# A change to a kernel

A Trainium2 kernel in raw Bass for eight cores. Each change is traced through the code before it is run; then its result is given, and at the end why.

## The inputs

The reference program's inputs, by name, type and shape, before any split over the cores:

~~~text
L0_attn_x: float32 [8, 2048, 1024]
L0_attn_w_in: float32 [2048, 1024]
L0_attn_w_conv: float32 [1024, 1, 4]
L0_attn_b_conv: float32 [1024]
L0_attn_w_gates: float32 [2048, 1024]
L0_attn_b_gates: float32 [2048]
L0_attn_forget_base: float32 [1024]
L0_attn_w_out: float32 [1024, 1024]
L0_ffn_sel_w: float32 [8192, 1024]
L0_ffn_sel_b: float32 [8192]
L0_ffn_comp_w: float32 [8, 1024, 1024]
L0_ffn_comp_b: float32 [8, 1024]
~~~

## The kernel

This version passes the check below. Parts that the changes do not touch are left out, as marked.

~~~python
import numpy as np
import concourse.bass as bass
import concourse.mybir as mybir
from contextlib import ExitStack
from concourse.bass_utils import run_bass_kernel_spmd
F32 = mybir.dt.float32
F32R = mybir.dt.float32r
U8 = mybir.dt.uint8
AF = mybir.ActivationFunctionType
OP = mybir.AluOpType
P = 128
D = 1024
KC = 8
T = 2048
TT = 512
NT = 4
EPS = 1e-5
S = 128.0
C_FB = 0
C_BCONV = 8
C_WCONV = 16
C_BGF = 48
C_BGI = 56
C_SELB = 64
C_CMPB = 128
C_EPS = 192
C_ONEP = 193
VW = 194
NW = 3
NB = 4
NE = 3
NS = 21
PRE = 3
UNITS = []
for _kind, _ms, _tiles in (("xa", range(8), (0,)), ("gate", range(4), (0,)),
                           ("gate", range(4, 8), (0, 1)), ("gate", range(4), (1, 2)),
# ... lines 37 to 40 left out
U_SC = len(UNITS)
# ... lines 42 to 46 left out
U_W2, U_W3 = [0, 0], [0, 0]
for _h in range(2):
    U_W2[_h] = len(UNITS)
# ... lines 50 to 52 left out
    U_W3[_h] = len(UNITS)
    for _m in range(8):
        UNITS.append(("out", _h, _m, (2 * _h, 2 * _h + 1), 160 + _m))
NU = len(UNITS)
WROWS = 168
GROUPS = []
GEND = []
# ... lines 60 to 63 left out
GBEG = [0] + GEND[:-1]
G_SC = GBEG[U_SC]
BANK = []
for _g, (_u, _t) in enumerate(GROUPS):
    BANK.append(_g % (4 if _u < U_SC else 8 if _u < U_W2[0] else 6))
PREV = []
# ... lines 70 to 72 left out
FIRST = {}
# ... lines 74 to 76 left out
EV = {}
# ... lines 78 to 80 left out
NEV = len(EV)
CONV = [(_t, _k) for _t in range(NT) for _k in range(8)]
def build():
    nc = bass.Bass("TRN2", target_bir_lowering=False, dynamic_dma_scratch_size=1024)
    xT = nc.dram_tensor("xT", [D, T], F32, kind="ExternalInput").ap()
    wall = nc.dram_tensor("wall", [WROWS * P, D], F32, kind="ExternalInput").ap()
    vecs_d = nc.dram_tensor("vecs", [P, VW], F32, kind="ExternalInput").ap()
    outT = nc.dram_tensor("outT", [D, T], F32, kind="ExternalOutput").ap()
    xaD = nc.dram_tensor("xaD", [D, T], F32).ap()
    ggD = nc.dram_tensor("ggD", [D, T], F32).ap()
    pcD = nc.dram_tensor("pcD", [D, T], F32).ap()
    gD = nc.dram_tensor("gD", [D, T], F32).ap()
    es = ExitStack()
    with es:
        def sb(n, s, d=F32):
            return es.enter_context(nc.sbuf_tensor(n, s, d))
        def sem(n):
            return es.enter_context(nc.semaphore(n))
        w32 = [sb(f"w32_{i}", [P, D]) for i in range(NW)]
        w0 = sb("w0", [P, D])
# ... lines 101 to 103 left out
        q2 = [sb(f"q2_{i}", [P, 8 * TT], F32R) for i in range(NT)]
        sm = sb("sm", [P, NS * TT])
        msk = sb("msk", [P, NT * TT], U8)
# ... lines 107 to 113 left out
        pg = [es.enter_context(nc.psum_tensor(f"pg{i}", [P, TT], F32))
              for i in range(8)]
        def slot(s):
            return sm[:, s * TT:(s + 1) * TT]
        def HB(c):
            return slot(c % 16)
        def EVS(e):
            return slot(16 + e % NE)
        def SQ(k):
            return slot(19 + k % 2)
        S1S, S2S = w0[:, 0:TT], w0[:, TT:2 * TT]
        S1P, S2P = pg[4][:, :], pg[5][:, :]
        def XS(c):
            return pg[6 + c % 2][:, :]
        def XL(c):
            lo = 14 * TT + 768 * (c % 2)
            return sm[:, lo:lo + 515]
        def PC(c):
            return slot(8 + c % 2)
        def M(t):
            return slot(t)
        def ACC(t):
            return slot(4 + t)
        def GST(q):
            return slot(12 + q % 2)
        def MSK(t):
            return msk[:, t * TT:(t + 1) * TT]
        def PCL(t, k):
            if t == 0:
                return slot((8, 9, 10, 11, 14, 15, 16, 17)[k])
            j = (8 * (t - 1) + k) % 3
            return slot(20) if j == 0 else w0[:, (j - 1) * TT:j * TT]
        def SF(j):
            return slot(j)
        def SI(j):
            return slot(4 + j)
        def AL(j):
            return slot(8 + j)
        def Z(j):
            return slot(12 + j)
        def GG(r):
            return slot(16 + r % 2)
        def XC(r):
            return slot(18 + r % 2)
        def OG(q):
            return slot(q % 8)
        def OX(q):
            return slot(8 + q % 8)
        d_w = [sem(f"d_w{i}") for i in range(NW)]
        d_wz, d_vec = sem("d_wz"), sem("d_vec")
        d_hb = [sem(f"d_hb{i}") for i in range(16)]
        d_ev = [sem(f"d_ev{i}") for i in range(NE)]
        d_xl = [sem("d_xl0"), sem("d_xl1")]
        d_pcs = [sem("d_pcs0"), sem("d_pcs1")]
        d_gs = [sem("d_gs0"), sem("d_gs1")]
        d_pca = sem("d_pca")
        d_pc = [sem(f"d_pc{i}") for i in range(3)]
        d_gg = [sem("d_gg0"), sem("d_gg1")]
        d_xc = [sem("d_xc0"), sem("d_xc1")]
        d_g = [sem(f"d_g{i}") for i in range(8)]
        d_x = [sem(f"d_x{i}") for i in range(8)]
        d_out = [sem(f"d_out{i}") for i in range(8)]
        mm, t_ln = sem("mm"), sem("t_ln")
        a_init, a_b1 = sem("a_init"), sem("a_b1")
        a_s0, a_sq, a_sc, a_m2 = sem("a_s0"), sem("a_sq"), sem("a_sc"), sem("a_m2")
# ... lines 179 to 182 left out
        p_init, p_df, p_b2 = sem("p_init"), sem("p_df"), sem("p_b2")
# ... lines 184 to 186 left out
        v_mk, v_mx, v_acc = sem("v_mk"), sem("v_mx"), sem("v_acc")
        v_xc = sem("v_xc")
        v_ut, v_u, v_scan, v_hc = sem("v_ut"), sem("v_u"), sem("v_scan"), sem("v_hc")
        v_y, v_y1, v_y2 = sem("v_y"), sem("v_y1"), sem("v_y2")
        v_o1, v_o2 = sem("v_o1"), sem("v_o2")
        block = es.enter_context(nc.Block())
        def cols(t_, k):
            return t_[:, k * TT:(k + 1) * TT]
        def f32(ap):
            return ap.bitcast(F32)
        def rows(d, k, lo, hi):
            return d[k * P:(k + 1) * P, lo:hi]
# ... lines 199 to 214 left out
        def _(sync):
            def load_w(u):
                if u >= NU:
                    return
                if u >= NW:
                    sync.wait_ge(p_b2, u - NW + 1)
                row = UNITS[u][4]
                sync.dma_start(out=w32[u % NW][:, :],
                               in_=wall[row * P:(row + 1) * P, :]).then_inc(d_w[u % NW], 16)
                if UNITS[u][0] == "cmp" and UNITS[u][2] == 0:
                    i = UNITS[u][1]
                    if i == 0:
                        sync.wait_ge(t_ln, 2 * NT)
                    else:
                        sync.wait_ge(p_df, 7 * i)
                    row = 16 + 16 * i + 1
                    sync.dma_start(out=w0[:, :],
                                   in_=wall[row * P:(row + 1) * P, :]).then_inc(d_wz, 16)
            def load_hb(c):
                t, k = divmod(c, 8)
                if c >= 16:
                    sync.wait_ge(v_xs, c - 15)
                sync.dma_start(out=HB(c), in_=rows(xT, k, t * TT, (t + 1) * TT),
                               ).then_inc(d_hb[c % 16], 16)
            def load_xl(c):
                t, k = CONV[c]
                if c == 0:
                    sync.wait_ge(v_xs, 8 * NT)
                    for s in range(NE):
                        sync.wait_ge(d_ev[s], 16 * ((NEV - s + NE - 1) // NE))
                if c >= 2:
                    sync.wait_ge(v_cv, 4 * (c - 1))
                e = EV[("xa", k, t)]
                sync.wait_ge(d_ev[e % NE], 16 * (e // NE + 1))
                if t == 0:
                    sync.dma_start(out=XL(c)[:, 3:515],
                                   in_=rows(xaD, k, 0, TT)).then_inc(d_xl[c % 2], 16)
                else:
                    e = EV[("xa", k, t - 1)]
                    sync.wait_ge(d_ev[e % NE], 16 * (e // NE + 1))
                    sync.dma_start(out=XL(c), in_=rows(xaD, k, t * TT - 3, (t + 1) * TT),
                                   ).then_inc(d_xl[c % 2], 16)
            def store_pc(c):
                t, k = CONV[c]
                sync.wait_ge(v_cv, 4 * (c + 1))
                sync.dma_start(out=rows(pcD, k, t * TT, (t + 1) * TT), in_=PC(c),
                               ).then_inc(d_pcs[c % 2], 16)
            def conv_io(c):
                if c >= 2:
                    store_pc(c - 2)
                load_xl(c)
            def load_pc(t, k):
                s = d_pca
                if t > 0:
                    j = 8 * (t - 1) + k
                    s = d_pc[j % 3]
                    if j >= 3:
                        sync.wait_ge(v_xc, 8 * t + k - 2)
                sync.dma_start(out=PCL(t, k), in_=rows(pcD, k, t * TT, (t + 1) * TT),
                               ).then_inc(s, 16)
            def load_gg(r):
                h, q = divmod(r, 16)
                k, tt = divmod(q, 2)
                t = 2 * h + tt
                if r >= 2:
                    sync.wait_ge(v_y, r - 1)
                else:
                    sync.wait_ge(v_xc, 8)
                sync.dma_start(out=GG(r), in_=rows(ggD, k, t * TT, (t + 1) * TT),
                               ).then_inc(d_gg[r % 2], 16)
            def load_xc(r):
                h, q = divmod(r, 16)
                k, tt = divmod(q, 2)
                t = 2 * h + tt
                if r >= 2:
                    sync.wait_ge(v_u, r - 1)
                sync.dma_start(out=XC(r), in_=rows(pcD, k, t * TT, (t + 1) * TT),
                               ).then_inc(d_xc[r % 2], 16)
            def load_g(q):
                h, p = divmod(q, 16)
                m, tt = divmod(p, 2)
                t = 2 * h + tt
                if p < 4:
                    sync.wait_ge(a_e2, 16 * (h + 1))
                elif p < 8:
                    sync.wait_ge(v_scan, 16 * (h + 1))
                else:
                    sync.wait_ge(v_o2, q - 7)
                sync.dma_start(out=OG(q), in_=rows(gD, m, t * TT, (t + 1) * TT),
                               ).then_inc(d_g[q % 8], 16)
            def load_x(q):
                h, p = divmod(q, 16)
                m, tt = divmod(p, 2)
                t = 2 * h + tt
                if p < 4:
                    sync.wait_ge(v_scan, 16 * (h + 1))
                elif p < 8:
                    sync.wait_ge(v_y, 16 * (h + 1))
                else:
                    sync.wait_ge(d_out[q % 8], 16 * (q // 8))
                sync.dma_start(out=OX(q), in_=rows(xT, m, t * TT, (t + 1) * TT),
                               ).then_inc(d_x[q % 8], 16)
            def load_gates(r):
                load_xc(r)
                load_gg(r)
# ... lines 320 to 325 left out
                load_hb(c)
            for u in range(NU):
                load_w(u + NW)
                if 5 <= u < 9:
                    load_hb(16 + 2 * (u - 5))
                    load_hb(17 + 2 * (u - 5))
                if 13 <= u < 17:
                    load_hb(24 + 2 * (u - 13))
                    load_hb(25 + 2 * (u - 13))
                c, late = divmod(u - U_SC - 5, 3)
                if late == 0 and 0 <= c < 32:
                    conv_io(c)
# ... lines 338 to 342 left out
                    for k in range(KC):
                        load_pc(0, k)
                if u == U_W2[0] - 1:
                    sync.wait_ge(p_df, 56)
                    for k in range(3):
                        load_pc(1, k)
                if u == U_W2[0] + 3:
                    for k in range(3, KC):
                        load_pc(1, k)
                    load_gates(0)
                    load_gates(1)
                for h in range(2):
                    v = u - U_W2[h] - 7
                    if 0 <= v < 13:
                        load_gates(16 * h + v + 2)
                    if h == 0 and u == U_W3[0] + 2:
                        for k in range(3):
                            load_pc(2, k)
                    if u == U_W3[h] + 3:
                        load_gates(16 * h + 15)
                        for p in range(8):
                            load_g(16 * h + p)
                        for p in range(8):
                            load_x(16 * h + p)
                        if h == 0:
                            for k in range(3, KC):
                                load_pc(2, k)
                            for k in range(3):
                                load_pc(3, k)
                            load_gates(16)
                            load_gates(17)
                v = u - U_W3[0] - 6
                if 0 <= v < 3:
                    load_pc(3, 3 + 2 * v)
                    if v < 2:
                        load_pc(3, 4 + 2 * v)
                v = u - U_W3[0] - 8
                if 0 <= v < 4:
                    for q in (8 + 2 * v, 9 + 2 * v):
                        load_g(q)
                        load_x(q)
            for q in range(24, 32):
                load_g(q)
                load_x(q)
            for s in range(8):
                sync.wait_ge(d_out[s], 16 * 4)
        @block.tensor
        def _(tensor):
            def operands(u, t):
                kind, i = UNITS[u][0], UNITS[u][1]
                if kind in ("f", "i"):
                    return q1[t % 2], q2[t % 2]
                if kind == "out":
                    return q1[2 + t % 2], q2[2 + t % 2]
                return q1[t], q2[t]
# ... lines 398 to 406 left out
            def ready(u, t, k):
                kind, i, n = UNITS[u][:3]
                if FIRST[t] == u:
                    tensor.wait_ge(v_xn, 8 * t + k + 1)
                if kind == "f" and n == 0:
                    tensor.wait_ge(v_xc, 8 * t + k + 1)
                if kind == "out" and n == 0:
                    tensor.wait_ge(v_y2, 16 * i + 2 * k + t % 2 + 1)
            def together(u0, n):
                g0, g1 = GBEG[u0], GEND[u0 + n - 1]
                for k in range(KC):
                    for g in range(g0, g1):
                        u, t = GROUPS[g]
                        if k == 0:
                            if PREV[g] is not None:
                                tensor.wait_ge(*evicted(PREV[g]))
                            tensor.wait_ge(p_b2, u + 1)
                        if u == u0:
                            ready(u, t, k)
                        last = pair(g, k)
                        if k == KC - 1:
                            last.then_inc(mm, 1)
            def unit(u, rows_after):
                tensor.wait_ge(p_b2, u + 1)
                for g in range(GBEG[u], GEND[u]):
                    t = GROUPS[g][1]
                    if PREV[g] is not None:
                        tensor.wait_ge(*evicted(PREV[g]))
                    for k in range(KC):
                        ready(u, t, k)
                        last = pair(g, k)
                    last.then_inc(mm, 1)
                    if g in rows_after:
                        ln_rows(rows_after[g])
            def ln_rows(t):
                tensor.wait_ge(a_sc, 2 * (t + 1))
                tensor.matmul(S1P, meanw[:, :], S1S, start=True, stop=True).then_inc(t_ln, 1)
                tensor.matmul(S2P, meanw[:, :], S2S, start=True, stop=True).then_inc(t_ln, 1)
            tensor.wait_ge(p_init, 2)
            ln_rows(0)
            together(0, PRE)
            for u in range(PRE, NU):
                if u in (U_W3[0], U_W3[1]):
                    together(u, PRE)
                elif not any(w < u < w + PRE for w in U_W3):
                    unit(u, {6: 1, 16: 2, 26: 3})
        @block.scalar
        def _(scalar):
            def split_b1(u):
                if u >= NU:
                    return
                if u >= NB:
                    scalar.wait_ge(mm, GEND[u - NB])
                if UNITS[u][0] == "sel":
                    scalar.wait_ge(p_df, 7 * UNITS[u][1] + UNITS[u][2])
                else:
                    scalar.wait_ge(d_w[u % NW], 16 * (u // NW + 1))
                scalar.activation(b1[u % NB][:, :], w32[u % NW][:, :], AF.Copy,
                                  scale=(S - 1.0) / S).then_inc(a_b1, 1)
            def bank_of(g):
                scalar.wait_ge(mm, g + 1)
                return pg[BANK[g]][:, :]
            def ln_sq(t, lo, hi):
                for k in range(lo, hi):
                    c = 8 * t + k
                    scalar.wait_ge(d_hb[c % 16], 16 * (c // 16 + 1))
                    if k == 0:
                        if t > 0:
                            scalar.wait_ge(v_xs, 8 * t)
                        scalar.activation(S1P, HB(c), AF.Copy).then_inc(a_s0, 1)
                        scalar.activation(S2P, HB(c), AF.Square).then_inc(a_sq, 1)
                        continue
                    if k >= 3:
                        scalar.wait_ge(v_s2, 7 * t + k - 2)
                    elif t > 0:
                        scalar.wait_ge(a_r, t)
                    scalar.activation(SQ(k), HB(c), AF.Square).then_inc(a_sq, 1)
            def ln_copy(t):
                scalar.wait_ge(v_s1, 7 * (t + 1))
                if t > 0:
                    scalar.wait_ge(t_ln, 2 * t)
                scalar.activation(S1S, S1P, AF.Copy).then_inc(a_sc, 1)
                scalar.wait_ge(v_s2, 7 * (t + 1))
                scalar.activation(S2S, S2P, AF.Copy).then_inc(a_sc, 1)
            def ln_rstd(t):
                scalar.wait_ge(t_ln, 2 * t + 1)
                scalar.activation(SQ(0), S1P, AF.Square).then_inc(a_m2, 1)
                scalar.wait_ge(v_var, t + 1)
                scalar.activation(SQ(0), SQ(0), AF.Ln, scale=1.0 / (S * S),
                                  bias=vecs[:, C_EPS:C_EPS + 1]).then_inc(a_lnv, 1)
                scalar.wait_ge(a_lnv, t + 1)
                scalar.activation(S2P, SQ(0), AF.Exp, scale=-0.5).then_inc(a_r, 1)
            def ln_x1(t, k):
                scalar.wait_ge(v_xs, 8 * t + k + 1)
                scalar.activation(cols(q1[t], k), XS(8 * t + k), AF.Copy,
                                  scale=1.0 / S).then_inc(a_x1, 1)
            def ln_step(g):
                for t, at in ((1, 2), (2, 12), (3, 22)):
                    n = g - at
                    if 0 <= n < 4:
                        ln_sq(t, *((0, 3), (3, 5), (5, 7), (7, 8))[n])
                    if n == 3:
                        ln_copy(t)
                    if n == 4:
                        ln_rstd(t)
                    per = (0, 2, 3, 4)[t]
                    for k in range(per * (n - 6), min(per * (n - 5), KC)):
                        if k >= 0:
                            ln_x1(t, k)
            def store_ev(e):
                kind, m, t = [key for key in EV if EV[key] == e][0]
                scalar.wait_ge(a_ev, e + 1)
                dst = xaD if kind == "xa" else ggD
                scalar.dma_start(out=rows(dst, m, t * TT, (t + 1) * TT), in_=EVS(e),
                                 ).then_inc(d_ev[e % NE], 16)
            def evict_first(u):
                kind, _, m, tiles, _ = UNITS[u]
                for g in range(GBEG[u], GEND[u]):
                    e = EV[(kind, m, GROUPS[g][1])]
                    src = bank_of(g)
                    if e >= NE:
                        scalar.wait_ge(d_ev[e % NE], 16 * (e // NE))
                    if kind == "xa":
                        scalar.activation(EVS(e), src, AF.Copy, scale=S).then_inc(a_ev, 1)
                    else:
                        scalar.activation(EVS(e), src, AF.Gelu).then_inc(a_ev, 1)
                    if e >= 1:
                        store_ev(e - 1)
                    ln_step(g)
            def store_g(q):
                i, t = divmod(q, 4)
                scalar.wait_ge(a_silu, q + 1)
                scalar.dma_start(out=rows(gD, i, t * TT, (t + 1) * TT), in_=GST(q),
                                 ).then_inc(d_gs[q % 2], 16)
            def silu(i, t):
                q = 4 * i + t
                scalar.wait_ge(v_acc, (7 * i + 6) * 4 + t + 1)
                if q >= 2:
                    scalar.wait_ge(d_gs[q % 2], 16 * (q // 2))
                else:
                    scalar.wait_ge(v_xs, 8 * NT)
                scalar.activation(GST(q), ACC(t), AF.Silu).then_inc(a_silu, 1)
                if q >= 1:
                    store_g(q - 1)
            def evict_cmp(u, t):
                _, i, n, _, _ = UNITS[u]
                src = bank_of(GBEG[u] + t)
                c = C_CMPB + i * 8 + n
                if n == 0:
                    if i > 0:
                        silu(i - 1, t)
                        scalar.wait_ge(a_silu, 4 * (i - 1) + t + 1)
                    elif t == 0:
                        scalar.wait_ge(v_xs, 8 * NT)
                    scalar.activation(ACC(t), src, AF.Identity,
                                      bias=vecs[:, c:c + 1]).then_inc(a_c0, 1)
                else:
                    scalar.activation(src, src, AF.Identity,
                                      bias=vecs[:, c:c + 1]).then_inc(a_cmp, 1)
            def xc1(t, k):
                if k == 0:
                    if t == 0:
                        scalar.wait_ge(d_pca, 16 * 8)
                    if t < 2:
                        scalar.wait_ge(mm, GEND[U_W2[0] - 1] - 3 + t)
                    else:
                        scalar.wait_ge(mm, GEND[U_W3[0] - 1])
                if t > 0:
                    j = 8 * (t - 1) + k
                    scalar.wait_ge(d_pc[j % 3], 16 * (j // 3 + 1))
                scalar.activation(cols(q1[t % 2], k), PCL(t, k), AF.Copy,
                                  scale=1.0 / S).then_inc(a_xc1, 1)
            def evict_gate(u):
                kind, h, k, tiles, _ = UNITS[u]
                for g in range(GBEG[u], GEND[u]):
                    tt = GROUPS[g][1] % 2
                    r, j = 16 * h + 2 * k + tt, 2 * (k % 2) + tt
                    src = bank_of(g)
                    if kind == "f":
                        if h == 0 and k < 2:
                            scalar.wait_ge(v_mk, 7 * 8 * 4)
                        elif k < 2:
                            scalar.wait_ge(v_o2, 8 + j + 1)
                        else:
                            scalar.wait_ge(a_e2, r - 3)
                        scalar.activation(SF(j), src, AF.Sigmoid,
                                          bias=vecs[:, C_BGF + k:C_BGF + k + 1],
                                          ).then_inc(a_fg, 1)
                    else:
                        if h == 0 and k < 2:
                            scalar.wait_ge(a_silu, 32)
                        elif k < 2:
                            scalar.wait_ge(v_o2, 12 + j + 1)
                        else:
                            scalar.wait_ge(v_scan, r - 3)
                        scalar.activation(SI(j), src, AF.Sigmoid,
                                          bias=vecs[:, C_BGI + k:C_BGI + k + 1],
                                          ).then_inc(a_ig, 1)
            def decay(h, k, tt):
                r, j = 16 * h + 2 * k + tt, 2 * (k % 2) + tt
                scalar.wait_ge(a_fg, r + 1)
                if r == 0:
                    scalar.wait_ge(v_xc, 8)
                    scalar.wait_ge(d_gs[0], 16 * 16)
                    scalar.wait_ge(d_gs[1], 16 * 16)
                elif h == 1 and k < 2:
                    scalar.wait_ge(d_out[j], 16 * 2)
                    scalar.wait_ge(d_out[4 + j], 16 * 2)
                if k >= 2:
                    scalar.wait_ge(v_y, r - 2 if tt == 0 else r - 3)
                scalar.activation(AL(j), SF(j), AF.Exp,
                                  scale=ce[:, k:k + 1]).then_inc(a_al, 1)
                scalar.activation(Z(j), SF(j), AF.Exp,
                                  scale=ce2[:, k:k + 1]).then_inc(a_e2, 1)
                scalar.wait_ge(a_e2, r + 1)
                scalar.activation(Z(j), Z(j), AF.Ln, scale=-1.0,
                                  bias=vecs[:, C_ONEP:C_ONEP + 1]).then_inc(a_lnz, 1)
                scalar.wait_ge(a_lnz, r + 1)
                scalar.activation(Z(j), Z(j), AF.Exp, scale=0.5).then_inc(a_beta, 1)
            def store_out(h, m):
                for tt in range(2):
                    q = 16 * h + 2 * m + tt
                    t = 2 * h + tt
                    scalar.wait_ge(v_o2, q + 1)
                    scalar.dma_start(out=rows(outT, m, t * TT, (t + 1) * TT), in_=OX(q),
                                     ).then_inc(d_out[q % 8], 16)
            scalar.wait_ge(d_vec, 16)
            scalar.activation(ce[:, :], vecs[:, C_FB:C_FB + KC], AF.Exp).then_inc(a_init, 1)
            scalar.wait_ge(a_init, 1)
# ... lines 636 to 648 left out
                ln_x1(0, k)
                if k < NB - 1:
                    split_b1(k + 1)
            for u in range(U_SC):
                evict_first(u)
                split_b1(u + NB)
            store_ev(NEV - 1)
            for u in range(U_SC, U_W2[0]):
                if UNITS[u][0] == "cmp":
                    for t in range(NT):
                        evict_cmp(u, t)
                        if u == U_W2[0] - 1 and t < 2:
                            for k in range(4 * t, 4 * t + 4):
                                xc1(0, k)
                split_b1(u + NB)
            for t in range(NT):
                silu(7, t)
                xc1(1, 2 * t)
                xc1(1, 2 * t + 1)
            store_g(31)
            for h in range(2):
                for k in range(KC):
# ... lines 671 to 674 left out
                        for kk in (k - 1, k):
                            for tt in range(2):
                                decay(h, kk, tt)
                if h == 0:
                    for k in range(KC):
                        xc1(2, k)
                for m in range(8):
                    split_b1(U_W3[h] + m + NB)
                    if h == 0 and 1 <= m < 5:
                        xc1(3, 2 * (m - 1))
                        xc1(3, 2 * (m - 1) + 1)
                    if m >= 1:
                        store_out(h, m - 1)
                store_out(h, 7)
        @block.gpsimd
        def _(gpsimd):
            def diff(u):
                _, i, n, _, _ = UNITS[u]
                gpsimd.wait_ge(d_w[u % NW], 16 * (u // NW + 1))
                gpsimd.wait_ge(d_wz, 16 * (i + 1))
                gpsimd.tensor_tensor(w32[u % NW][:, :], w32[u % NW][:, :], w0[:, :],
                                     OP.subtract).then_inc(p_df, 1)
            gpsimd.memset(meanw[:, :], 1.0 / D).then_inc(p_init, 1)
            gpsimd.memset(hcarry[:, :], 0.0).then_inc(p_init, 1)
            for u in range(NU):
                if u + 1 < NU and UNITS[u + 1][0] == "sel":
                    diff(u + 1)
                gpsimd.wait_ge(a_b1, u + 1)
                gpsimd.tensor_tensor(b2[u % NB][:, :], w32[u % NW][:, :],
                                     f32(b1[u % NB][:, :]), OP.subtract).then_inc(p_b2, 1)
        @block.vector
        def _(vector):
# ... lines 707 to 719 left out
            def ln_var(t):
                vector.wait_ge(a_m2, t + 1)
                vector.wait_ge(t_ln, 2 * t + 2)
                vector.tensor_tensor(SQ(0), S2P, SQ(0), OP.subtract).then_inc(v_var, 1)
            def ln_x2(t, k):
                c = 8 * t + k
                vector.wait_ge(a_x1, c + 1)
                vector.scalar_tensor_tensor(cols(q2[t], k), f32(cols(q1[t], k)), -(S - 1.0),
                                            XS(c), OP.mult, OP.add).then_inc(v_xn, 1)
# ... lines 729 to 741 left out
            def conv(c):
                t, k = CONV[c]
                xl = XL(c)
                w = C_WCONV + k * 4
                if t == 0:
                    if c >= 2:
                        vector.wait_ge(v_cv, 4 * (c - 1))
                    vector.memset(xl[:, 0:3], 0.0).then_inc(v_pad, 1)
                    vector.wait_ge(v_pad, c + 1)
                vector.wait_ge(d_xl[c % 2], 16 * (c // 2 + 1))
                if c >= 2:
                    vector.wait_ge(d_pcs[c % 2], 16 * (c // 2))
                vector.tensor_scalar(PC(c), xl[:, 3:515], vecs[:, w + 3:w + 4],
                                     bcs[:, k:k + 1], OP.mult, OP.add).then_inc(v_cv, 1)
                for n, j in enumerate((2, 1, 0)):
                    vector.wait_ge(v_cv, 4 * c + n + 1)
                    vector.scalar_tensor_tensor(
                        PC(c), xl[:, j:j + TT], vecs[:, w + j:w + j + 1], PC(c),
                        OP.mult, OP.add).then_inc(v_cv, 1)
# ... lines 761 to 782 left out
            def choose(u, t):
                _, i, n, _, _ = UNITS[u]
                g = GBEG[u] + t
                e = (7 * i + n - 1) * 4 + t
                vector.wait_ge(a_cmp, e + 1)
                vector.wait_ge(v_mk, e + 1)
                if n == 1:
                    vector.wait_ge(a_c0, 4 * i + t + 1)
                else:
                    vector.wait_ge(v_acc, e - NT + 1)
                vector.copy_predicated(ACC(t), MSK(t), pg[BANK[g]][:, :],
                                       ).then_inc(v_acc, 1)
            def xc2(t, k):
                vector.wait_ge(a_xc1, 8 * t + k + 1)
                vector.scalar_tensor_tensor(cols(q2[t % 2], k), f32(cols(q1[t % 2], k)),
                                            -(S - 1.0), PCL(t, k), OP.mult,
                                            OP.add).then_inc(v_xc, 1)
            def recur(h, k, tt):
                r, j = 16 * h + 2 * k + tt, 2 * (k % 2) + tt
                ut, y = pg[6][:, :], pg[7][:, :]
                y1, y2 = cols(q1[2 + tt], k), cols(q2[2 + tt], k)
                if r == 0:
                    vector.wait_ge(v_acc, 7 * 8 * 4)
                else:
                    vector.wait_ge(v_u, r)
                vector.wait_ge(a_ig, r + 1)
                vector.wait_ge(a_beta, r + 1)
                vector.tensor_tensor(ut, SI(j), Z(j), OP.mult).then_inc(v_ut, 1)
                vector.wait_ge(d_xc[r % 2], 16 * (r // 2 + 1))
                vector.wait_ge(v_ut, r + 1)
                vector.tensor_tensor(SI(j), ut, XC(r), OP.mult).then_inc(v_u, 1)
                vector.wait_ge(v_u, r + 1)
                if tt == 1:
                    vector.wait_ge(v_scan, r)
                    first = Z(j - 1)[:, TT - 1:TT]
                else:
                    if h == 1:
                        vector.wait_ge(v_hc, k + 1)
                    first = hcarry[:, k:k + 1]
                vector.tensor_tensor_scan(Z(j), AL(j), SI(j), first,
                                          OP.mult, OP.add).then_inc(v_scan, 1)
                vector.wait_ge(v_scan, r + 1)
                if tt == 1 and h == 0:
                    vector.tensor_copy(hcarry[:, k:k + 1],
                                       Z(j)[:, TT - 1:TT]).then_inc(v_hc, 1)
                vector.wait_ge(d_gg[r % 2], 16 * (r // 2 + 1))
                if r > 0:
                    vector.wait_ge(v_y2, r)
                vector.tensor_tensor(y, Z(j), GG(r), OP.mult).then_inc(v_y, 1)
                if r % 16 == 0:
                    vector.wait_ge(mm, GEND[U_W2[h] - 1])
                vector.wait_ge(v_y, r + 1)
                vector.tensor_scalar(y1, y, 1.0 / S, None, OP.mult).then_inc(v_y1, 1)
                vector.wait_ge(v_y1, r + 1)
                vector.scalar_tensor_tensor(y2, f32(y1), -(S - 1.0), y, OP.mult,
                                            OP.add).then_inc(v_y2, 1)
            def combine(h, m, tt):
                q = 16 * h + 2 * m + tt
                g = GBEG[U_W3[h] + m] + tt
                vector.wait_ge(mm, g + 1)
                vector.wait_ge(d_g[q % 8], 16 * (q // 8 + 1))
                vector.tensor_tensor(OG(q), pg[BANK[g]][:, :], OG(q),
                                     OP.mult).then_inc(v_o1, 1)
                vector.wait_ge(d_x[q % 8], 16 * (q // 8 + 1))
                vector.wait_ge(v_o1, q + 1)
                vector.tensor_tensor(OX(q), OG(q), OX(q), OP.add).then_inc(v_o2, 1)
            vector.wait_ge(d_vec, 16)
            for i in range(8):
# ... lines 851 to 868 left out
                    conv(c)
            for t in range(NT):
                choose(U_W2[0] - 1, t)
                if t < 2:
                    for k in range(4 * t, 4 * t + 4):
                        xc2(0, k)
            for k in range(KC):
                xc2(1, k)
            for h in range(2):
                for k in range(KC):
                    for tt in range(2):
                        recur(h, k, tt)
                if h == 0:
                    for k in range(KC):
                        xc2(2, k)
                for m in range(8):
                    if h == 0 and 1 <= m < 5:
                        xc2(3, 2 * (m - 1))
                        xc2(3, 2 * (m - 1) + 1)
                    combine(h, m, 0)
                    combine(h, m, 1)
    return nc
def _prep(L0_attn_x, L0_attn_w_in, L0_attn_w_conv, L0_attn_b_conv,
          L0_attn_w_gates, L0_attn_b_gates, L0_attn_forget_base,
          L0_attn_w_out, L0_ffn_sel_w, L0_ffn_sel_b, L0_ffn_comp_w,
          L0_ffn_comp_b):
    A = lambda v: np.ascontiguousarray(np.asarray(v, dtype=np.float32))
# ... lines 896 to 950 left out
~~~

## The check

Each version is built for the chip and then run in the instruction-level simulator with its race detector on. The run must end, and the outputs must be finite and agree with the reference within bounds. A version can fail by a data race, a semaphore race, a deadlock, NaN or inf, wrong values, a read of memory that it has not written, or a refusal by the build. The simulator fills memory that was never written with NaN and refuses most reads of bytes that still belong to an earlier tile. The race detector takes semaphore waits and drains, with what follows from them, as order. Queue order serves between TensorE's matmuls and transposes, except in the row-tile case below; on another engine it does not order a compute instruction's write after an earlier compute instruction's read, whatever the distance. It also counts as data races, when nothing orders them, two engines on one PSUM bank and 32-partition quadrant, reads included; two matmuls from different row tiles of one tiling mode into one bank and quadrant; and two Pool instructions in which different Q7 cores both read or both write the same 16 partitions, the cores being counted from each operand's start partition. A wait on an engine's compute instruction covers its earlier compute instructions. Most reads of SBUF or PSUM bytes last written under another tensor's name are refused, padding included.

## Change 1, to the kernel above

~~~diff
--- before.py
+++ after.py
@@ -30,7 +30,8 @@
 NB = 4
 NE = 3
 NS = 21
-PRE = 3
+PRE = 4
+PRE3 = 3
 UNITS = []
 for _kind, _ms, _tiles in (("xa", range(8), (0,)), ("gate", range(4), (0,)),
                            ("gate", range(4, 8), (0, 1)), ("gate", range(4), (1, 2)),
@@ -141,8 +142,12 @@
         def PCL(t, k):
             if t == 0:
                 return slot((8, 9, 10, 11, 14, 15, 16, 17)[k])
-            j = (8 * (t - 1) + k) % 3
-            return slot(20) if j == 0 else w0[:, (j - 1) * TT:j * TT]
+            if t == 1:
+                return (X4(0), X4(1), X4(2), slot(18), slot(19), slot(8), slot(9),
+                        slot(10))[k]
+            return f32(cols(q2[t % 2], k))
+        def X4(j):
+            return (slot(20), w0[:, 0:TT], w0[:, TT:2 * TT], msk[:, :].bitcast(F32))[j]
         def SF(j):
             return slot(j)
         def SI(j):
@@ -156,9 +161,17 @@
         def XC(r):
             return slot(18 + r % 2)
         def OG(q):
-            return slot(q % 8)
+            p = q % 16
+            return slot(p if p < 8 else (18, 19, 16, 17)[p % 4])
         def OX(q):
-            return slot(8 + q % 8)
+            p = q % 16
+            return slot(4 + p) if 4 <= p < 12 else X4(p % 4)
+        def use_g(q):
+            h, p = divmod(q, 16)
+            return (p, h + 1) if p < 8 else (8 + p % 4, 2 * h + (2 if p >= 12 else 1))
+        def use_x(q):
+            h, p = divmod(q, 16)
+            return (p, h + 1) if 4 <= p < 12 else (p % 4, 2 * h + (2 if p >= 12 else 1))
         d_w = [sem(f"d_w{i}") for i in range(NW)]
         d_wz, d_vec = sem("d_wz"), sem("d_vec")
         d_hb = [sem(f"d_hb{i}") for i in range(16)]
@@ -167,12 +180,12 @@
         d_pcs = [sem("d_pcs0"), sem("d_pcs1")]
         d_gs = [sem("d_gs0"), sem("d_gs1")]
         d_pca = sem("d_pca")
-        d_pc = [sem(f"d_pc{i}") for i in range(3)]
+        d_pc = [sem(f"d_pc{i}") for i in range(24)]
         d_gg = [sem("d_gg0"), sem("d_gg1")]
         d_xc = [sem("d_xc0"), sem("d_xc1")]
-        d_g = [sem(f"d_g{i}") for i in range(8)]
-        d_x = [sem(f"d_x{i}") for i in range(8)]
-        d_out = [sem(f"d_out{i}") for i in range(8)]
+        d_g = [sem(f"d_g{i}") for i in range(12)]
+        d_x = [sem(f"d_x{i}") for i in range(12)]
+        d_out = [sem(f"d_out{i}") for i in range(12)]
         mm, t_ln = sem("mm"), sem("t_ln")
         a_init, a_b1 = sem("a_init"), sem("a_b1")
         a_s0, a_sq, a_sc, a_m2 = sem("a_s0"), sem("a_sq"), sem("a_sc"), sem("a_m2")
@@ -264,30 +277,36 @@
                     store_pc(c - 2)
                 load_xl(c)
             def load_pc(t, k):
-                s = d_pca
-                if t > 0:
-                    j = 8 * (t - 1) + k
-                    s = d_pc[j % 3]
-                    if j >= 3:
-                        sync.wait_ge(v_xc, 8 * t + k - 2)
+                if t == 1 and k == 0:
+                    sync.wait_ge(p_df, 56)
+                if t == 1 and k >= 5:
+                    sync.wait_ge(v_xc, k - 4)
+                if t >= 2 and k == 0:
+                    sync.wait_ge(mm, GEND[U_W3[0] - 1])
                 sync.dma_start(out=PCL(t, k), in_=rows(pcD, k, t * TT, (t + 1) * TT),
-                               ).then_inc(s, 16)
+                               ).then_inc(d_pc[8 * (t - 1) + k] if t > 0 else d_pca, 16)
             def load_gg(r):
                 h, q = divmod(r, 16)
                 k, tt = divmod(q, 2)
                 t = 2 * h + tt
-                if r >= 2:
+                if q >= 2:
                     sync.wait_ge(v_y, r - 1)
-                else:
+                elif h == 0:
                     sync.wait_ge(v_xc, 8)
+                else:
+                    sync.wait_ge(v_o2, 15 + q)
                 sync.dma_start(out=GG(r), in_=rows(ggD, k, t * TT, (t + 1) * TT),
                                ).then_inc(d_gg[r % 2], 16)
             def load_xc(r):
                 h, q = divmod(r, 16)
                 k, tt = divmod(q, 2)
                 t = 2 * h + tt
-                if r >= 2:
+                if q >= 2:
                     sync.wait_ge(v_u, r - 1)
+                elif h == 0:
+                    sync.wait_ge(v_xc, 12 + q)
+                else:
+                    sync.wait_ge(v_o2, 13 + q)
                 sync.dma_start(out=XC(r), in_=rows(pcD, k, t * TT, (t + 1) * TT),
                                ).then_inc(d_xc[r % 2], 16)
             def load_g(q):
@@ -298,22 +317,30 @@
                     sync.wait_ge(a_e2, 16 * (h + 1))
                 elif p < 8:
                     sync.wait_ge(v_scan, 16 * (h + 1))
-                else:
-                    sync.wait_ge(v_o2, q - 7)
+                elif p < 10:
+                    sync.wait_ge(v_u, 16 * (h + 1))
+                elif p < 12:
+                    sync.wait_ge(v_y, 16 * (h + 1))
+                else:
+                    sync.wait_ge(v_o2, q - 3)
                 sync.dma_start(out=OG(q), in_=rows(gD, m, t * TT, (t + 1) * TT),
-                               ).then_inc(d_g[q % 8], 16)
+                               ).then_inc(d_g[use_g(q)[0]], 16)
             def load_x(q):
                 h, p = divmod(q, 16)
                 m, tt = divmod(p, 2)
                 t = 2 * h + tt
-                if p < 4:
+                if 4 <= p < 8:
                     sync.wait_ge(v_scan, 16 * (h + 1))
-                elif p < 8:
+                elif 8 <= p < 12:
                     sync.wait_ge(v_y, 16 * (h + 1))
-                else:
-                    sync.wait_ge(d_out[q % 8], 16 * (q // 8))
+                elif q >= 4:
+                    i, n = use_x(q)
+                    sync.wait_ge(d_out[i], 16 * (n - 1))
+                else:
+                    sync.wait_ge(v_xc, 16)
+                    sync.wait_ge(v_acc, 7 * 8 * 4)
                 sync.dma_start(out=OX(q), in_=rows(xT, m, t * TT, (t + 1) * TT),
-                               ).then_inc(d_x[q % 8], 16)
+                               ).then_inc(d_x[use_x(q)[0]], 16)
             def load_gates(r):
                 load_xc(r)
                 load_gg(r)
@@ -326,12 +353,12 @@
                 load_hb(c)
             for u in range(NU):
                 load_w(u + NW)
-                if 5 <= u < 9:
-                    load_hb(16 + 2 * (u - 5))
-                    load_hb(17 + 2 * (u - 5))
-                if 13 <= u < 17:
-                    load_hb(24 + 2 * (u - 13))
-                    load_hb(25 + 2 * (u - 13))
+                if 1 <= u < 5:
+                    load_hb(16 + 2 * (u - 1))
+                    load_hb(17 + 2 * (u - 1))
+                if 10 <= u < 14:
+                    load_hb(24 + 2 * (u - 10))
+                    load_hb(25 + 2 * (u - 10))
                 c, late = divmod(u - U_SC - 5, 3)
                 if late == 0 and 0 <= c < 32:
                     conv_io(c)
@@ -343,49 +370,41 @@
                     for k in range(KC):
                         load_pc(0, k)
                 if u == U_W2[0] - 1:
-                    sync.wait_ge(p_df, 56)
-                    for k in range(3):
+                    for k in range(5):
                         load_pc(1, k)
-                if u == U_W2[0] + 3:
-                    for k in range(3, KC):
+                if u == U_W2[0]:
+                    for k in range(5, KC):
                         load_pc(1, k)
+                if u == U_W2[0] + 2:
                     load_gates(0)
                     load_gates(1)
                 for h in range(2):
                     v = u - U_W2[h] - 7
                     if 0 <= v < 13:
                         load_gates(16 * h + v + 2)
-                    if h == 0 and u == U_W3[0] + 2:
-                        for k in range(3):
-                            load_pc(2, k)
+                    if u == U_W2[h] + 13:
+                        for p in range(4):
+                            load_x(16 * h + p)
                     if u == U_W3[h] + 3:
                         load_gates(16 * h + 15)
-                        for p in range(8):
+                        for p in range(4):
                             load_g(16 * h + p)
-                        for p in range(8):
+                        for p in range(4, 8):
+                            load_g(16 * h + p)
                             load_x(16 * h + p)
-                        if h == 0:
-                            for k in range(3, KC):
-                                load_pc(2, k)
-                            for k in range(3):
-                                load_pc(3, k)
-                            load_gates(16)
-                            load_gates(17)
-                v = u - U_W3[0] - 6
-                if 0 <= v < 3:
-                    load_pc(3, 3 + 2 * v)
-                    if v < 2:
-                        load_pc(3, 4 + 2 * v)
-                v = u - U_W3[0] - 8
-                if 0 <= v < 4:
-                    for q in (8 + 2 * v, 9 + 2 * v):
-                        load_g(q)
-                        load_x(q)
-            for q in range(24, 32):
-                load_g(q)
-                load_x(q)
-            for s in range(8):
-                sync.wait_ge(d_out[s], 16 * 4)
+                            if h == 0:
+                                for k in range(4 * p - 16, 4 * p - 12):
+                                    load_pc(2 + k // 8, k % 8)
+                    v = u - U_W3[h]
+                    if 4 <= v < 8:
+                        for q in (16 * h + 2 * v, 16 * h + 2 * v + 1):
+                            load_g(q)
+                            load_x(q)
+                if u == U_W3[0] + 7:
+                    load_gates(16)
+                    load_gates(17)
+            for s in range(12):
+                sync.wait_ge(d_out[s], 16 * (4 if s < 4 else 2))
         @block.tensor
         def _(tensor):
             def operands(u, t):
@@ -447,9 +466,9 @@
             together(0, PRE)
             for u in range(PRE, NU):
                 if u in (U_W3[0], U_W3[1]):
-                    together(u, PRE)
-                elif not any(w < u < w + PRE for w in U_W3):
-                    unit(u, {6: 1, 16: 2, 26: 3})
+                    together(u, PRE3)
+                elif not any(w < u < w + PRE3 for w in U_W3):
+                    unit(u, {3: 1, 13: 2, 23: 3})
         @block.scalar
         def _(scalar):
             def split_b1(u):
@@ -501,7 +520,7 @@
                 scalar.activation(cols(q1[t], k), XS(8 * t + k), AF.Copy,
                                   scale=1.0 / S).then_inc(a_x1, 1)
             def ln_step(g):
-                for t, at in ((1, 2), (2, 12), (3, 22)):
+                for t, at in ((1, -1), (2, 9), (3, 19)):
                     n = g - at
                     if 0 <= n < 4:
                         ln_sq(t, *((0, 3), (3, 5), (5, 7), (7, 8))[n])
@@ -509,10 +528,9 @@
                         ln_copy(t)
                     if n == 4:
                         ln_rstd(t)
-                    per = (0, 2, 3, 4)[t]
-                    for k in range(per * (n - 6), min(per * (n - 5), KC)):
-                        if k >= 0:
-                            ln_x1(t, k)
+                    if 7 <= n < 11:
+                        ln_x1(t, 2 * (n - 7))
+                        ln_x1(t, 2 * (n - 7) + 1)
             def store_ev(e):
                 kind, m, t = [key for key in EV if EV[key] == e][0]
                 scalar.wait_ge(a_ev, e + 1)
@@ -564,16 +582,14 @@
                     scalar.activation(src, src, AF.Identity,
                                       bias=vecs[:, c:c + 1]).then_inc(a_cmp, 1)
             def xc1(t, k):
-                if k == 0:
-                    if t == 0:
-                        scalar.wait_ge(d_pca, 16 * 8)
-                    if t < 2:
-                        scalar.wait_ge(mm, GEND[U_W2[0] - 1] - 3 + t)
-                    else:
-                        scalar.wait_ge(mm, GEND[U_W3[0] - 1])
                 if t > 0:
-                    j = 8 * (t - 1) + k
-                    scalar.wait_ge(d_pc[j % 3], 16 * (j // 3 + 1))
+                    scalar.wait_ge(d_pc[8 * (t - 1) + k], 16)
+                elif k == 0:
+                    scalar.wait_ge(d_pca, 16 * 8)
+                if k == 0 and t < 2:
+                    scalar.wait_ge(mm, GEND[U_W2[0] - 1] - 3 + t)
+                elif k == 0:
+                    scalar.wait_ge(mm, GEND[U_W3[0] - 1])
                 scalar.activation(cols(q1[t % 2], k), PCL(t, k), AF.Copy,
                                   scale=1.0 / S).then_inc(a_xc1, 1)
             def evict_gate(u):
@@ -586,7 +602,7 @@
                         if h == 0 and k < 2:
                             scalar.wait_ge(v_mk, 7 * 8 * 4)
                         elif k < 2:
-                            scalar.wait_ge(v_o2, 8 + j + 1)
+                            scalar.wait_ge(v_o2, j + 1)
                         else:
                             scalar.wait_ge(a_e2, r - 3)
                         scalar.activation(SF(j), src, AF.Sigmoid,
@@ -596,7 +612,7 @@
                         if h == 0 and k < 2:
                             scalar.wait_ge(a_silu, 32)
                         elif k < 2:
-                            scalar.wait_ge(v_o2, 12 + j + 1)
+                            scalar.wait_ge(v_o2, 4 + j + 1)
                         else:
                             scalar.wait_ge(v_scan, r - 3)
                         scalar.activation(SI(j), src, AF.Sigmoid,
@@ -606,12 +622,12 @@
                 r, j = 16 * h + 2 * k + tt, 2 * (k % 2) + tt
                 scalar.wait_ge(a_fg, r + 1)
                 if r == 0:
-                    scalar.wait_ge(v_xc, 8)
+                    scalar.wait_ge(v_xc, 16)
                     scalar.wait_ge(d_gs[0], 16 * 16)
                     scalar.wait_ge(d_gs[1], 16 * 16)
                 elif h == 1 and k < 2:
-                    scalar.wait_ge(d_out[j], 16 * 2)
-                    scalar.wait_ge(d_out[4 + j], 16 * 2)
+                    scalar.wait_ge(d_out[4 + j], 16)
+                    scalar.wait_ge(d_out[8 + j], 16)
                 if k >= 2:
                     scalar.wait_ge(v_y, r - 2 if tt == 0 else r - 3)
                 scalar.activation(AL(j), SF(j), AF.Exp,
@@ -629,7 +645,7 @@
                     t = 2 * h + tt
                     scalar.wait_ge(v_o2, q + 1)
                     scalar.dma_start(out=rows(outT, m, t * TT, (t + 1) * TT), in_=OX(q),
-                                     ).then_inc(d_out[q % 8], 16)
+                                     ).then_inc(d_out[use_x(q)[0]], 16)
             scalar.wait_ge(d_vec, 16)
             scalar.activation(ce[:, :], vecs[:, C_FB:C_FB + KC], AF.Exp).then_inc(a_init, 1)
             scalar.wait_ge(a_init, 1)
@@ -649,6 +665,7 @@
                 ln_x1(0, k)
                 if k < NB - 1:
                     split_b1(k + 1)
+            ln_step(-1)
             for u in range(U_SC):
                 evict_first(u)
                 split_b1(u + NB)
@@ -657,14 +674,12 @@
                 if UNITS[u][0] == "cmp":
                     for t in range(NT):
                         evict_cmp(u, t)
-                        if u == U_W2[0] - 1 and t < 2:
-                            for k in range(4 * t, 4 * t + 4):
-                                xc1(0, k)
+                        if u == U_W2[0] - 1:
+                            for k in range(4):
+                                xc1(t // 2, 4 * (t % 2) + k)
                 split_b1(u + NB)
             for t in range(NT):
                 silu(7, t)
-                xc1(1, 2 * t)
-                xc1(1, 2 * t + 1)
             store_g(31)
             for h in range(2):
                 for k in range(KC):
@@ -675,17 +690,12 @@
                         for kk in (k - 1, k):
                             for tt in range(2):
                                 decay(h, kk, tt)
-                if h == 0:
-                    for k in range(KC):
-                        xc1(2, k)
                 for m in range(8):
                     split_b1(U_W3[h] + m + NB)
-                    if h == 0 and 1 <= m < 5:
-                        xc1(3, 2 * (m - 1))
-                        xc1(3, 2 * (m - 1) + 1)
-                    if m >= 1:
-                        store_out(h, m - 1)
-                store_out(h, 7)
+                    store_out(h, m)
+                    if h == 0 and m in (2, 4):
+                        for k in range(KC):
+                            xc1(2 + m // 4, k)
         @block.gpsimd
         def _(gpsimd):
             def diff(u):
@@ -840,10 +850,12 @@
                 q = 16 * h + 2 * m + tt
                 g = GBEG[U_W3[h] + m] + tt
                 vector.wait_ge(mm, g + 1)
-                vector.wait_ge(d_g[q % 8], 16 * (q // 8 + 1))
+                i, n = use_g(q)
+                vector.wait_ge(d_g[i], 16 * n)
                 vector.tensor_tensor(OG(q), pg[BANK[g]][:, :], OG(q),
                                      OP.mult).then_inc(v_o1, 1)
-                vector.wait_ge(d_x[q % 8], 16 * (q // 8 + 1))
+                i, n = use_x(q)
+                vector.wait_ge(d_x[i], 16 * n)
                 vector.wait_ge(v_o1, q + 1)
                 vector.tensor_tensor(OX(q), OG(q), OX(q), OP.add).then_inc(v_o2, 1)
             vector.wait_ge(d_vec, 16)
@@ -869,24 +881,18 @@
                     conv(c)
             for t in range(NT):
                 choose(U_W2[0] - 1, t)
-                if t < 2:
-                    for k in range(4 * t, 4 * t + 4):
-                        xc2(0, k)
-            for k in range(KC):
-                xc2(1, k)
+                for k in range(4):
+                    xc2(t // 2, 4 * (t % 2) + k)
             for h in range(2):
                 for k in range(KC):
                     for tt in range(2):
                         recur(h, k, tt)
-                if h == 0:
-                    for k in range(KC):
-                        xc2(2, k)
                 for m in range(8):
-                    if h == 0 and 1 <= m < 5:
-                        xc2(3, 2 * (m - 1))
-                        xc2(3, 2 * (m - 1) + 1)
                     combine(h, m, 0)
                     combine(h, m, 1)
+                    if h == 0 and m in (2, 4):
+                        for k in range(KC):
+                            xc2(2 + m // 4, k)
     return nc
 def _prep(L0_attn_x, L0_attn_w_in, L0_attn_w_conv, L0_attn_b_conv,
           L0_attn_w_gates, L0_attn_b_gates, L0_attn_forget_base,
~~~

### Trace

1. Hunks in order.
- Constants: `PRE` goes from 3 to 4, and `PRE3 = 3` is new.
- `PCL`: t=1 uses `X4(0..2)` and slots 18, 19, 8, 9, 10; t=2 and 3 use q2 itself. `X4` adds `msk` bitcast to F32.
- `OG`, `OX`, `use_g`, `use_x`: new slot and semaphore maps.
- Semaphores: `d_pc` 3 to 24; `d_g`, `d_x`, `d_out` 8 to 12.
- `load_pc`, `load_gg`, `load_xc`, `load_g`, `load_x`: new waits.
- Sync loop: `load_hb` earlier, gate and out loads moved, final drain over 12.
- Tensor: `together(u, PRE3)`, and `unit(u, {3: 1, 13: 2, 23: 3})`.
- Scalar: `ln_step` offsets -1, 9, 19 and a call `ln_step(-1)`; `xc1`, gate and decay waits, and the store's semaphore.
- Vector: `combine` waits, and new places for `xc2`.

2. `PRE = 4`, banks and buffers. `together(0, PRE)` spans `GBEG[0]` to `GEND[3]-1`. The xa units have tiles `(0,)`, one group each, so groups 0..3, on banks 0..3 through `_g % 4`. It needs `p_b2` up to 4. `split_b1(3)` is issued after `ln_x1(0, 2)` (`k < NB - 1`), has no `mm` wait because u < NB, and waits for `load_w(3)`, which waits `p_b2 >= 1`. None of this depends on a matmul of `together`, and b1/b2 have four buffers. Widening the prologue in itself fits.

3. Operands of the new maps. `msk` is 4*512 U8 bytes per partition, thus 512 F32, the shape of a slot. `f32(cols(q2[t % 2], k))` is a 512-column view under q2's own name; `xc2` reads it and writes the same columns in place. The semaphore growth is 21+4+4+4 = 33; the DMA semaphores then number 95, and the others visible are some fifty, under the 256 on the core, of which some are reserved.

4. `PCL` at t=1. k=0..4 are loaded after `sync.wait_ge(p_df, 56)`, so no diff still reads w0. k=5..7 go to slots 8, 9, 10 after `v_xc >= 1, 2, 3`, the trips that read `PCL(0, 0..2)`. Is the scalar's wait for `d_pc[5]` circular? The sync queue reaches `u == U_W2[0]` after `load_w(U_W2[0]+3)`, needing `p_b2 >= U_W2[0]+1`, which comes from splits made before the last cmp unit; `xc1(0, 0)` comes earlier in the scalar's queue. No cycle.

5. `OG`/`OX` reuse. q=8 writes slot 18 after `v_u >= 16`; q=10 writes slot 16 after `v_y >= 16`; q=12 rewrites slot 18 after `v_o2 >= 9`, the combine of q=8. `load_xc(16)` rewrites slot 18 after `v_o2 >= 13`, the combine of q=12; `load_gg(17)` rewrites slot 17 after 16, the combine of q=15. `d_x[0]` serves q = 0, 12, 16, 28 with n = 1, 2, 3, 4, each load after the preceding store through `16 * (n - 1)`. `decay` at h=1 writes slots 8+j and 12+j, which held `OX(4+j)` and `OX(8+j)`, after `d_out[4 + j]` and `d_out[8 + j]`. These accesses are ordered.

6. q2 as landing place. `load_pc(2, 0)` waits `mm >= GEND[U_W3[0] - 1]`, so all h=0 gate matmuls on q2[0] and q2[1] are over; the out units use q2[2], q2[3]. `xc2` follows `xc1` through `a_xc1`, and `xc1` waits for its own `d_pc`. Closed by `scalar.wait_ge(d_pc[8 * (t - 1) + k], 16)`.

7. LN timing on the scalar, tile 1, `at = -1`. `ln_step(-1)` gives n=0, `ln_sq(1, 0, 3)`. After group 0, n=1: k=3, 4; group 1: k=5, 6; group 2: n=3, k=7 and `ln_copy(1)`, which raises `a_sc` to 4. After group 3, n=4: `ln_rstd(1)`, whose first line is `scalar.wait_ge(t_ln, 2 * t + 1)`, t_ln >= 3. `ln_rows(0)` supplies t_ln = 2. Who supplies the third?

8. The increments of `t_ln` are only in `ln_rows`. It is called as `ln_rows(0)` before `together`, and inside `unit` by `if g in rows_after: ln_rows(rows_after[g])`. `together` has no such line. The key for tile 1 is 3. The unit loop is `for u in range(PRE, NU)`, so its first u is 4 and its first g is `GBEG[4] = GEND[3]`, which is 4. Group 3 is issued by `together(0, 4)`. In the kernel before the change, PRE was 3 and the key was 6, issued by `unit(6, ...)`, so the call was made.

9. Can the numbering differ, since the lines that build `GROUPS` are left out? `GBEG = [0] + GEND[:-1]`, and four units with at least one group each make `GEND[3]` at least 4, so group 3 is always inside `together(0, 4)`. `ln_rows(1)` is therefore never issued.

10. Can `ln_rows(2)` release the wait? It is called after group 13 and waits `a_sc >= 6`. `a_sc` 5 and 6 come from `ln_copy(2)`, at n=3 with `at = 9`, in the scalar's queue after group 12. The scalar is held at group 3 with `a_sc = 4`. Tensor also stalls: it needs later evictions and splits, and tile 1's `v_xn`. The gpsimd queue lacks `a_b1`, and sync lacks `p_b2`. Nothing else raises `t_ln`.

11. Does something fail earlier? `ln_sq(1, 0, 3)` overwrites S1P and S2P after `v_xs >= 8` and SQ after `a_r >= 1`. `load_hb(16..23)` at u=1..4 waits `v_xs` 1..8, reached by tile 0. The left-out `ln_sums` and `ln_scale` are not edited. No earlier fault appears.

12. The remaps of slots and semaphores hold up on the lines given. The missing `ln_rows(1)` is certain on every schedule: the scalar engine waits for `t_ln >= 3`, which nothing can raise. The forecast is a deadlock early in the first phase, at `ln_rstd(1)`.

Verdict before the run: it deadlocks (chance of passing: 3 in 100).

### Result

The version deadlocked.

~~~text
DeadlockException: Deadlock detected!
simulate(): machine quiescent with 5 timeline(s) still parked — deadlock:
  Core 0: PL waits for ACT, ACT waits for PE, PE waits for PL.
  Core 0: PL is stuck at I-14636 (EventSemaphore, just before kernel.py:713): a_b1 (Sem198) is 7 and must be >= 8. ACT I-12330 (Activation, kernel.py:483) would add 1, but comes 8 instructions after I-12322, where ACT is stuck; 196 more instructions would add to it.
  Core 0: ACT is stuck at I-12322 (EventSemaphore, just before kernel.py:512): t_ln (Sem196) is 2 and must be >= 3. PE I-1284 (Matmult, kernel.py:462) would add 1, but comes 134 instructions after I-1150, where PE is stuck; 3 more instructions would add to it.
  Core 0: PE is stuck at I-1150 (EventSemaphore, just before kernel.py:422): p_b2 (Sem219) is 7 and must be >= 8. PL I-14637 (TensorTensor, kernel.py:713) would add 1, but comes 1 instruction after I-14636, where PL is stuck; 196 more instructions would add to it.
  Core 0: SP is stuck at I-96 (EventSemaphore, just before kernel.py:235): p_b2 (Sem219) is 7 and must be >= 8. PL I-14637 (TensorTensor, kernel.py:713) would add 1, but comes 1 instruction after I-14636, where PL is stuck; 196 more instructions would add to it.
  Core 0: DVE is stuck at I-15341 (EventSemaphore, just before kernel.py:733): a_m2 (Sem202) is 1 and must be >= 2. ACT I-12323 (Activation, kernel.py:512) would add 1, but comes 1 instruction after I-12322, where ACT is stuck; 2 more instructions would add to it.
~~~

## Trying a fix

Steps 7 to 9 found it: ACT waits for `t_ln` 3 and has 2; PE's remaining adders, I-1284 and 3 more, are only tiles 2 and 3. The repair must issue tile 1's pair: right after `together(0, PRE)`, where group 3 ends, keeping the advanced schedule.

~~~diff
--- before.py
+++ after.py
@@ -465,9 +465,10 @@
             ln_rows(0)
             together(0, PRE)
+            ln_rows(1)
             for u in range(PRE, NU):
                 if u in (U_W3[0], U_W3[1]):
                     together(u, PRE3)
                 elif not any(w < u < w + PRE3 for w in U_W3):
-                    unit(u, {3: 1, 13: 2, 23: 3})
+                    unit(u, {13: 2, 23: 3})
         @block.scalar
         def _(scalar):
~~~

The new call waits for `a_sc` 4, which `ln_copy(1)` gives after the eviction of group 2; that needs only matmuls already issued. It raises `t_ln` to 4, so `ln_rstd(1)` and `ln_var(1)` proceed, and the total becomes 8, as the w0 load needs. Keys 13 and 23 lie in later units. The remaining risk is a fault in the slot remaps that the early deadlock hid; recounting their waits shows none. Chance of passing: 86 in 100.

The patched version passed the check.

The run confirms that the missing `t_ln` pair was the whole deadlock and that the slot and semaphore maps pass in this check; it was not run on a chip. The patch cures the fault and keeps `PRE = 4`. The call stands where the key 3 asked for it: after group 3 and before group 4.

## Why change 1 failed

The rule comes from the code: a wait needs an increment that some queue issues, and a key in `rows_after` acts only if `unit` issues its group. Before the change `PRE = 3` left group 6, the key for tile 1, to `unit(6, ...)`, so the missing lookup in `together` did no harm. A chip would hang too, since these are ordinary semaphore waits.

The trace in hindsight. The forecast was right. Step 8 decided it, with step 7 for the wait and step 10 for ruling out `ln_rows(2)`. Step 9 settles the left-out `GROUPS` lines by counting; step 11 leans on left-out lines of the vector queue, and the failing run reached `ln_rstd(1)` without an earlier failure. The slot and semaphore maps of steps 4 to 6 were not all reached in that run; the patched version keeps them unchanged and passes.

To carry over. When a prologue constant changes how many groups a special routine issues, check that every group-keyed side action, such as `rows_after`, still names a group issued by the routine that looks up the key.
